# A change to a kernel

A Trainium2 kernel in raw Bass. Each change is traced through the code before it is run; then its result is given, and at the end why.

## The inputs

From the reference program:

~~~python
kernel_name = 'mk_xattn_ffn_d1_seqx_r8_d5d75f'
~~~

The reference program's inputs, by name, type and shape:

~~~text
x: float32 [8, 56, 128]
ctx_1024: float32 [8, 1500, 128]
L0_xattn_Wq: float32 [128, 1024]
L0_xattn_Wk: float32 [128, 1024]
L0_xattn_Wv: float32 [128, 1024]
L0_xattn_Wo: float32 [1024, 128]
L0_ffn_phi_w: float32 [2048, 128]
L0_ffn_phi_b: float32 [2048]
L0_ffn_expert_w: float32 [64, 128, 128]
L0_ffn_expert_b: float32 [64, 128]
~~~

## The kernel

This version passes the check below. Parts that the changes do not touch are left out, as marked.

~~~python
from contextlib import ExitStack
import concourse.bass as bass
from concourse import mybir
F32 = mybir.dt.float32
F32R = mybir.dt.float32r
ALU = mybir.AluOpType
ACT = mybir.ActivationFunctionType
AX = mybir.AxisListType
def xattn_softmoe_kernel(
    nc: bass.Bass,
    x: bass.AP,
    ctx_1024: bass.AP,
# ... lines 13 to 21 left out
):
    B, T, D = x.shape
    M = ctx_1024.shape[1]
    INNER = Wq.shape[1]
    DH = 64
    HEADS = INNER // DH
    ROWS = HEADS * T
    NT = ROWS // 128
    NC = 12
    CK = M // NC
    KB = 3
    KW = M // KB
    CPB = NC // KB
    PAIRS = B // 2
    PT = 2 * T
# ... lines 37 to 39 left out
    N_EXP, _, H = expert_w.shape
    SLOTS = phi_w.shape[0]
    P_SLOT = SLOTS // N_EXP
    NS = SLOTS // 128
    EPT = 128 // P_SLOT
    NQ = TOK // PT
    LC = SLOTS // 512
    BW = 256
    BR = SLOTS // BW
    assert ROWS == NT * 128 and NT == 7 and M == NC * CK and KW <= 512 and D == 128
# ... lines 50 to 53 left out
    def wait(eng, sem, value):
        if isinstance(value, int) and value <= 0:
            return
        eng.wait_ge(sem, value)
    with ExitStack() as ctx:
        def sem(name):
            return ctx.enter_context(nc.semaphore(name))
        def sb(name, shape, dt=F32):
            return ctx.enter_context(nc.sbuf_tensor(name, shape, dt))
        scores = ctx.enter_context(nc.psum_tensor("scores", [128, KB, 512], F32))
        turned = ctx.enter_context(nc.psum_tensor("turned", [128, 2, 512], F32))
        acc = ctx.enter_context(nc.psum_tensor("acc", [128, 512], F32))
        misc = ctx.enter_context(nc.psum_tensor("misc", [128, 2, 512], F32))
# ... lines 67 to 69 left out
        x_sb = sb("x_sb", [PT, NQ, D])
        b_hl = sb("b_hl", [128, BW], F32R)
        pick = sb("pick", [128, BR], F32R)
        x2n = sb("x2n", [PT, NQ, D])
        xnT = sb("xnT", [D, TOK])
        x2nT = yT = xnT
        phiT = sb("phiT", [D, SLOTS])
# ... lines 77 to 81 left out
        def at(name, shape, dt, address):
            return nc.alloc_sbuf_tensor_at(name, shape, dt, offset=address)
# ... lines 84 to 88 left out
        def take(name, shape, dt=F32):
            address = place[0]
            place[0] += (nbytes(shape) + 31) // 32 * 32
            return at(name, shape, dt, address), address
        pT_h, pT_h_at = take("pT_h", [128, NP, NC, 128], F32R)
        pT_l, pT_l_at = take("pT_l", [128, NP, NC, 128], F32R)
        TILE = nbytes([1, NC, 128])
        prob0, prob_at = take("prob0", [128, M])
        prob = [prob0, take("prob1", [128, M])[0]]
        ctx_nh0, n0_at = take("ctx_nh0", [CK, NC, D], F32R)
        ctx_nl0, _ = take("ctx_nl0", [CK, NC, D], F32R)
# ... lines 100 to 110 stand in the diff
        qk_raw, _ = take("qk_raw", [D, HEADS, T])
        ctx_nh, ctx_nl, ctx_th, ctx_tl = [ctx_nh0, ctx_nh1], [ctx_nl0, ctx_nl1], [ctx_th0, ctx_th1], [ctx_tl0, ctx_tl1]
        qk_h, qk_l = [qk_h0, qk_h1], [qk_l0, qk_l1]
        wqk, wqk_at = take("wqk", [D, HEADS, D])
        wvo, _ = take("wvo", [D, HEADS, D])
        oT, oT_at = take("oT", [D, 2, HEADS, T])
        oT_cols = oT[:, :, :, :].rearrange("p b h t -> p b (h t)")
        rbc, rbc_at = take("rbc", [128, 384])
        small, _ = take("small", [128, 36])
        bankmax = small[:, 0:2 * KB].rearrange("p (u k) -> p u k", u=2)
        negmax, den, rden = small[:, 6:8], small[:, 8:22], small[:, 22:36]
        half_stat, _ = take("half_stat", [PT, P_SLOT])
# ... lines 123 to 129 stand in the diff
        KB4 = 4096
        wq_sb = at("wq_sb", [D, INNER], F32, pT_h_at)
        wk_sb = at("wk_sb", [D, INNER], F32, pT_h_at + KB4)
        wqT = at("wqT", [128, HEADS // 2, D], F32, pT_h_at + 2 * KB4)
        wkT = at("wkT", [128, HEADS // 2, D], F32, pT_h_at + 3 * KB4)
        xn = at("xn", [PT, NQ, D], F32, pT_h_at + 4 * KB4)
        wv_sb = at("wv_sb", [D, INNER], F32, pT_h_at + 3 * TILE)
        wo_sb = at("wo_sb", [128, HEADS // 2, D], F32, pT_h_at + 3 * TILE + KB4)
        wvT = at("wvT", [128, HEADS // 2, D], F32, pT_h_at + 3 * TILE + 2 * KB4)
        KB8 = 8192
        phi_sb = at("phi_sb", [128, NS, D], F32, phi_at)
        b_raw = at("b_raw", [128, BW], F32, disp0_at)
        logit = [logit0, logit1, at("logit2", [PT, SLOTS], F32, t0_at), at("logit3", [PT, SLOTS], F32, t1_at + KB8)]
# ... lines 143 to 148 stand in the diff
        cmax = [at(f"cmax{q}", [PT, P_SLOT], F32, stats_at[q] + 256) for q in range(NQ)]
        csum = cmax
        combT = at("combT", [128, NS, TOK], F32, pT_h_at)
        ew = at("ew", [D, N_EXP, H], F32, pT_l_at)
        eb = at("eb", [128, NS, H], F32, n0_at)
        xt = at("xt", [128, NS, D], F32, disp0_at)
        xtT = at("xtT", [128, NS, 128], F32, wqk_at)
        yt = at("yt", [128, NS, H], F32, raw_at)
        out_sb = at("out_sb", [PT, NQ, D], F32, oT_at + 2048)
        xt_st = at("xt_st", [128, NS, 6], F32, rbc_at)
        xt_mv = at("xt_mv", [128, NS, 2], F32, rbc_at + 384)
        xt_var = at("xt_var", [128, NS], F32, rbc_at + 512)
        xt_rs = at("xt_rs", [128, NS], F32, rbc_at + 576)
        xt_nb = at("xt_nb", [128, NS], F32, rbc_at + 640)
# ... lines 163 to 172 left out
        ln_rs = sem("ln_rs")
        xn_ready = sem("xn_ready")
        setup_pe = sem("setup_pe")
        setup_act = sem("setup_act")
        setup_dve = sem("setup_dve")
        ctx0_in = [sem(f"ctx0_in{k}") for k in range(KB)]
        ctx_in = sem("ctx_in")
# ... lines 180 to 185 stand in the diff
        qk_hi = sem("qk_hi")
        qk_lo = sem("qk_lo")
        qkb_hi = sem("qkb_hi")
        qkb_lo = sem("qkb_lo")
        scores_pe = sem("scores_pe")
        bmax_dve = sem("bmax_dve")
        negmax_dve = sem("negmax_dve")
# ... lines 193 to 214 left out
        phi_cp = sem("phi_cp")
# ... lines 216 to 221 left out
        logit_act = sem("logit_act")
        dmax_dve = sem("dmax_dve")
        cmax_dve = sem("cmax_dve")
        dsub_pool = sem("dsub_pool")
# ... lines 226 to 252 left out
        nb_pool = sem("nb_pool")
        tanh_act = sem("tanh_act")
        xtT_pe = sem("xtT_pe")
        xtT_act = sem("xtT_act")
        yt_pe = sem("yt_pe")
        yt_dve = sem("yt_dve")
        y2_pe = sem("y2_pe")
# ... lines 260 to 265 stand in the diff
        def bank(k):
            return [scores[:, 0, :], scores[:, 1, :], scores[:, 2, :], turned[:, 0, :],
                    turned[:, 1, :], acc[:, :], misc[:, 0, :], misc[:, 1, :]][k]
        RING = (T0, T1, S1, S2)
        LOGIT_BANKS = ((M0, M0, M1, M0), (M0, M0, M1, M0), (M0, M1, M0, M1), RING)
        SLOT_BANKS = (S0, ACC, M1, M0)
        def blocks4(ap, w=128):
# ... lines 273 to 275 left out
        LAST = PAIRS - 1
        HALF = SLOTS // 2
        QUARTER = SLOTS // 4
        EPB = N_EXP // LC
        PARTS = ((0, LAST), (LAST, NQ))
        block = ctx.enter_context(nc.Block())
        @block.sync
        def _(sp):
            sp.dma_start(x_sb[:, :, :], x_v).then_inc(x_in, 16)
            for k in range(KB):
# ... lines 286 to 294 stand in the diff
                row = rden_row[grp].rearrange("r t -> (r t)")[0:128 * w]
                sp.wait_ge(rden_dve, n)
                sp.dma_start(row.rearrange("(r t) -> r t", t=w), rden[:, a * NT + t0:a * NT + t1]).then_inc(rden_out, 16)
# ... lines 298 to 303 stand in the diff
                sp.dma_start(b_raw[p:p + BR, :], phi_b.rearrange("(c e) -> c e", c=BR)).then_inc(bias_in, 16)
            sp.dma_start(phi_sb[:, :, :], phi_w.rearrange("(k p) d -> p k d", p=128)).then_inc(phi_in, 16)
            for b in range(B):
                if b > 0:
                    spread_rden(NG * b, (b + 1) % 2, 2)
                spread_rden(NG * b + 1, b % 2, 0)
                if b + 2 < B:
                    load_ctx(b + 2)
                spread_rden(NG * b + 2, b % 2, 1)
            sp.wait_ge(pv_pe, NG * (B - 1))
            eb_v = expert_b.rearrange("(k n) h -> n k h", n=EPT)
            for n in range(EPT):
                sp.dma_start(eb[n * P_SLOT:(n + 1) * P_SLOT, :, :],
                             eb_v[n].partition_broadcast(P_SLOT)).then_inc(eb_in, 16)
            sp.wait_ge(pv_pe, NG * B)
            sp.dma_start(ew[:, :, :], expert_w.rearrange("n d h -> d n h")).then_inc(ew_in, 16)
            for part, (q0, q1) in enumerate(PARTS):
                sp.wait_ge(out_dve, part + 1)
                sp.dma_start(out_v[:, q0:q1, :], out_sb[:, q0:q1, :]).then_inc(stored, 16)
            sp.wait_ge(stored, 16 * len(PARTS))
        @block.gpsimd
        def _(pool):
            gp = nc.gpsimd
            gp.memset(ident[:, :], 0.0).then_inc(zeroed, 1)
            gp.memset(zero[:, :], 0.0).then_inc(zeroed, 1)
            gp.memset(neghalf[:, :], -0.5).then_inc(zeroed, 1)
            pool.wait_ge(zeroed, 3)
            gp.affine_select(out=ident[:, :], in_=ident[:, :], compare_op=ALU.not_equal,
# ... lines 332 to 334 left out
            gp.tensor_tensor(pick[:, :], ident[:, 0:BR], ident[:, 32:32 + BR], ALU.add).then_inc(pick_ready, 1)
            def split_ctx(b, a, first=False):
                if first:
                    for k in range(KB):
                        pool.wait_ge(ctx0_in[k], 16)
                else:
                    pool.wait_ge(ctx_in, 16 * b)
                wait(pool, pv_pe, NG * (b - 1))
                gp.tensor_tensor(ctx_nh[a][:, :, :].rearrange("p j d -> p (j d)"),
                                 ctx_raw[:, :, :].rearrange("p j d -> p (j d)"),
                                 zero[0:CK, :].broadcast_to([CK, NC * D]), ALU.add).then_inc(nat_hi, 1)
# ... lines 346 to 351 stand in the diff
                gp.tensor_tensor(qk_h[1][:, :, :].rearrange("p h t -> p (h t)"),
                                 qk_raw[:, :, :].rearrange("p h t -> p (h t)"),
                                 zero[:, :].broadcast_to([D, ROWS]), ALU.add).then_inc(qkb_hi, 1)
                pool.wait_ge(qkb_hi, i + 1)
                gp.tensor_tensor(qk_l[1][:, :, :], qk_raw[:, :, :],
                                 qk_h[1][:, :, :].bitcast(F32), ALU.subtract).then_inc(qkb_lo, 1)
            def root(n, q0, q1):
                pool.wait_ge(ln_var, n + 1)
                gp.tensor_tensor(lnrs[:, q0:q1], lnvar[:, q0:q1], neghalf[0:PT, q0:q1],
                                 ALU.pow).then_inc(ln_rs, 1)
            def by_expert(ap):
# ... lines 363 to 368 stand in the diff
            def dispatch_scale(q):
                pool.wait_ge(drec_dve, q + 1)
                gp.tensor_tensor(by_expert(disp[q]), by_expert(disp[q]),
                                 dsum[q][:, :].unsqueeze(2).broadcast_to([PT, N_EXP, P_SLOT]),
                                 ALU.mult).then_inc(disp_pool, 1)
            def combine_scale(q, end=SLOTS):
                pool.wait_ge(crec_dve, q + 1)
                part = comb[q][:, 0:end].rearrange("p (n s) -> p n s", s=P_SLOT)
                gp.tensor_tensor(part, part,
                                 csum[q][:, :].unsqueeze(1).broadcast_to([PT, end // P_SLOT, P_SLOT]),
                                 ALU.mult).then_inc(comb_pool, 1)
            def combine_shift(q, n0=0, n1=N_EXP):
                pool.wait_ge(cmax_dve, q + 1)
                if q == LAST:
                    pool.wait_ge(last_dsub, LC)
                gp.tensor_tensor(by_expert(comb[q])[:, n0:n1, :], by_expert(logit[q])[:, n0:n1, :],
                                 cmax[q][:, :].unsqueeze(1).broadcast_to([PT, n1 - n0, P_SLOT]),
                                 ALU.subtract).then_inc(csub_pool, 1)
            def last_scale(c):
                e0, e1 = EPB * c, EPB * c + EPB
                pool.wait_ge(last_drec, c + 1)
                gp.tensor_tensor(by_expert(disp[LAST])[:, e0:e1, :], by_expert(disp[LAST])[:, e0:e1, :],
                                 dsum[LAST][:, e0:e1].unsqueeze(2).broadcast_to([PT, EPB, P_SLOT]),
                                 ALU.mult).then_inc(last_disp, 1)
            def slot_root(r):
                pool.wait_ge(mv_dve, r + 1)
                ks = slice(4 * r, 4 * r + 4)
                gp.tensor_scalar(xt_nb[:, ks], xt_mv[:, ks, 0], -1.0, None, ALU.mult)
                gp.tensor_scalar(xt_var[:, ks], xt_mv[:, ks, 1], EPS, None, ALU.add).then_inc(var_pool, 1)
                pool.wait_ge(var_pool, r + 1)
                gp.tensor_tensor(xt_rs[:, ks], xt_var[:, ks], neghalf[:, 0:4], ALU.pow).then_inc(rs_pool, 1)
                pool.wait_ge(rs_pool, r + 1)
                gp.tensor_tensor(xt_nb[:, ks], xt_nb[:, ks], xt_rs[:, ks], ALU.mult).then_inc(nb_pool, 1)
# ... lines 402 to 408 stand in the diff
            pool.wait_ge(bias_hi, 1)
# ... lines 410 to 430 stand in the diff
            dispatch_scale(1)
            combine_scale(1)
            dispatch_shift(2)
            combine_shift(2)
            dispatch_scale(2)
            root(4, 3, 4)
            pool.wait_ge(x2n_dve, 4)
# ... lines 438 to 443 left out
            slot_root(1)
            combine_shift(LAST, 0, N_EXP // 2)
            slot_root(2)
            combine_shift(LAST, N_EXP // 2, N_EXP)
            slot_root(3)
            combine_scale(LAST, QUARTER)
        @block.tensor
# ... lines 451 to 461 stand in the diff
            def make_qk(i, r, m):
                for c in range(4):
                    last = mm(misc[:, m, PT * c:PT * c + PT], wqk[:, 4 * r + c, :],
                              xnT[:, bass.ds(i * PT, PT)], start=True, stop=True)
                last.then_inc(qk_pe, 1)
            def turn_weight(w, half, k):
# ... lines 468 to 473 left out
                for c in range(4):
                    j = r // 2 * 4 + c
                    last = mm(bank(k)[:, 128 * c:128 * c + 128], wT[p:p + DH, j, :],
                              right[p:p + DH, j, :], start=True, stop=True)
                last.then_inc(setup_pe, 1)
            pe.wait_ge(ident_ready, 1)
# ... lines 480 to 496 stand in the diff
            pe.wait_ge(setup_act, 2)
            head_products(wqT, wkT, 2, T0)
            pe.wait_ge(setup_act, 3)
            pe.wait_ge(setup_dve, 4)
            pe.wait_ge(ctxT_lo, 2)
            make_qk(0, 0, 0)
            pe.wait_ge(ctxT_lo, 3)
            make_qk(0, 1, 1)
            def make_scores(g, a, t):
                wait(pe, exp_act, g)
                rows = slice(128 * t, 128 * t + 128)
                hi = qk_h[a][:, :, :].rearrange("p h t -> p (h t)")[:, rows]
                lo = qk_l[a][:, :, :].rearrange("p h t -> p (h t)")[:, rows]
                for k in range(KB):
                    o = scores[:, k, 0:KW]
                    keys = slice(KW * k, KW * k + KW)
                    mm(o, hi, ctx_th[a][:, keys], start=True, stop=False)
                    mm(o, hi, ctx_tl[a][:, keys], start=False, stop=False)
                    mm(o, lo, ctx_th[a][:, keys], start=False, stop=True).then_inc(scores_pe, 1)
            def turn_probs(g, u, k):
                m = (KB * u + k) % 2
                wait(pe, pT_lo, KB * g + k - 1)
# ... lines 519 to 525 left out
            def context_product(b, grp, chunks, by_bank=False):
# ... lines 527 to 531 left out
                if chunks[0] == 0:
                    if not by_bank:
                        pe.wait_ge(pT_lo, KB * (b * NT + t1))
                    pe.wait_ge(ctx_nat, b + 1)
                    wait(pe, oT_dve, NG * b + grp)
                for j in chunks:
                    if by_bank and j % CPB == 0:
                        pe.wait_ge(pT_lo, KB * (b * NT + t1 - 1) + j // CPB + 1)
# ... lines 540 to 542 left out
                    last = mm(o, ctx_nl[a][:, j, :], hi, start=False, stop=(j == NC - 1))
                if chunks[-1] == NC - 1:
                    last.then_inc(pv_pe, 1)
            def spread_last_rden():
                t0, t1 = GROUPS[2]
                for t in range(t0, t1):
                    last = tr(misc[:, 0, 128 * (t - t0):128 * (t - t0) + 128],
                              rden[:, NT + t:NT + t + 1].broadcast_to([128, 128]), ident[:, :])
                last.then_inc(rbc_pe, 1)
            def project(r):
                for h in range(8 * r, 8 * r + 8):
                    last = mm(misc[:, 1, 0:PT].rearrange("p (b t) -> p b t", b=2), wvo[:, h, :],
# ... lines 555 to 560 left out
            def turn_y(q, k):
                pe.wait_ge(y_act, q + 1)
                tr(bank(k)[0:PT, 0:D], yT[:, PT * q:PT * q + PT], ident[:, :]).then_inc(yturn_pe, 1)
# ... lines 564 to 574 left out
            def mid_step(b, t):
# ... lines 576 to 578 left out
                    turn_phi(0, M0)
                if b in (4, 6) and t == 0:
                    pe.wait_ge(logit_act, LC * q + 2)
                    logits(q, 3)
                if b in (2, 4, 6) and t == 6:
                    turn_y((b - 2) // 2, M1)
                if b in (3, 5, 7) and t == 1:
# ... lines 586 to 605 stand in the diff
                    else:
                        wait(pe, x2nT_act, i)
                    make_qk(i + 1, t - 2, 1)
                if b == 2 and t <= 2:
                    if t == 0:
                        pe.wait_ge(qk_lo, 4 * (i + 1))
                    else:
# ... lines 613 to 619 stand in the diff
                    pe.wait_ge(pick_ready, 1)
                    logits(i - 1, 0)
                if b in (3, 5) and t == 5:
                    pe.wait_ge(logit_act, LC * (i - 1) + 1)
                    logits(i - 1, 1)
                if b in (3, 5) and t == 6:
                    pe.wait_ge(qk_lo, 4 * (i + 1) + 4)
# ... lines 627 to 629 left out
                if b == B - 1 and t == 3:
                    pe.wait_ge(logit_act, 2 * LC + 2)
                    logits(2, 3)
                if a == 0 and b > 0 and t == 4:
                    pe.wait_ge(oT_dve, NG * b)
                    if b == 2:
                        pe.wait_ge(phi_cp, LC)
                    else:
                        pe.wait_ge(logit_act, LC * q + 3)
# ... lines 639 to 641 left out
            def share(b, t):
                if t == 0:
                    return (b - 1, 1, range(6, NC)) if b > 0 else None
                if t <= 2:
                    return (b - 1, 2, range(6 * t - 6, 6 * t)) if b > 0 else None
                if t == 6:
                    return (b, 1, range(6)) if b < B - 1 else (b, 1, range(NC))
                if b == 0:
                    return (b, 0, range(6 * t - 24, 6 * t - 18)) if t > 3 else None
                return (b, 0, range(4 * t - 12, 4 * t - 8))
            def half(b, first=False):
                i, a = b // 2, b % 2
                for t in range(NT):
                    g = b * NT + t
# ... lines 656 to 662 stand in the diff
                        pe.wait_ge(qk_lo, i * 4 + rounds_of_qk(t))
                    make_scores(g, a, t)
                    if before:
                        turn_probs(g - 1, u, 0)
                        turn_probs(g - 1, u, 1)
                    mid_step(b, t)
                    if first:
                        if t == 0:
# ... lines 671 to 674 left out
                            pe.wait_ge(setup_dve, 5)
                            pe.wait_ge(qk_lo, 1)
                            make_qk(0, 2, 0)
                        if t == 1:
                            pe.wait_ge(setup_act, 5)
                            turn_weight(wv_sb, 1, ACC)
                            pe.wait_ge(qk_lo, 2)
                            make_qk(0, 3, 1)
                        if t == 2:
                            pe.wait_ge(setup_dve, 6)
# ... lines 685 to 702 stand in the diff
                        context_product(part[0], part[1], part[2][0:-1])
                    if before:
                        turn_probs(g - 1, u, 2)
                    if part:
                        context_product(part[0], part[1], part[2][-1:])
                    if not first:
                        end_step(b, t)
            for b in range(B):
                half(b, first=(b == 0))
# ... lines 712 to 719 left out
            def turn_comb(q):
                pe.wait_ge(comb_pool, q + 1)
                for r in range(4):
# ... lines 723 to 726 left out
                    elif q == 2:
                        pe.wait_ge(logit_act, 3 * LC + r + 1)
                    elif q == LAST:
# ... lines 730 to 738 left out
            pe.wait_ge(logit_act, 2 * LC + 3)
# ... lines 740 to 743 left out
            context_product(B - 1, 2, range(CPB, NC), by_bank=True)
            turn_comb(0)
            pe.wait_ge(logit_act, 3 * LC)
# ... lines 747 to 757 left out
            for c in range(LC):
# ... lines 759 to 779 left out
            def experts(r):
                pe.wait_ge(xtT_act, r + 1)
                for k in range(4 * r, 4 * r + 4):
                    for e in range(EPT):
                        p = slice(P_SLOT * e, P_SLOT * e + P_SLOT)
# ... lines 785 to 787 left out
            def combine(part, r):
                pe.wait_ge(yt_dve, max(r, part) + 1)
                q0, q1 = PARTS[part]
                for k in range(4 * r, 4 * r + 4):
                    for q in range(q0, q1):
                        last = mm(bank(SLOT_BANKS[part])[0:PT, H * (q - q0):H * (q - q0) + H],
# ... lines 794 to 815 left out
        def _(act):
            act.dma_start(wq_sb[:, :], Wq).then_inc(wq_in, 16)
            act.dma_start(wk_sb[:, :], Wk).then_inc(wk_in, 16)
            act.dma_start(wv_sb[:, :], Wv).then_inc(wvo_in, 16)
            act.dma_start(wo_sb[:, :, :], Wo.rearrange("(j p) n -> p j n", p=128)).then_inc(wvo_in, 16)
            act.wait_ge(ln_var, 1)
            nc.scalar.activation(lnvar[:, :], lnvar[:, :], ACT.Sqrt).then_inc(ln_std, 1)
            def copy_out(n, dst, k, scale=None):
                act.wait_ge(setup_pe, n)
# ... lines 825 to 833 stand in the diff
                    wait(act, qkb_lo, i)
                both = misc[:, m, 0:4 * PT].rearrange("p (h b t) -> p b h t", h=4, b=2)
                nc.scalar.copy(qk_raw[:, 4 * r:4 * r + 4, :], both[:, 1])
                nc.scalar.copy(qk_h[0][:, 4 * r:4 * r + 4, :], both[:, 0]).then_inc(qk_hi, 1)
            def hi_probs(g, u, t, k):
                act.wait_ge(turned_pe, KB * g + (k + 1))
                nc.scalar.copy(pT_h[0:CK, PLACES[g // NT % 2][t], CPB * k:CPB * k + CPB, :],
                               turned[0:CK, (KB * u + k) % 2, :].rearrange("p (c r) -> p c r", c=CPB)
                               ).then_inc(pT_hi, 1)
            def exp_tile(g, u, a, t):
                act.wait_ge(negmax_dve, g + 1)
                nc.scalar.activation(prob[u][:, :].rearrange("p (k w) -> p k w", k=KB), scores[:, :, 0:KW],
                                     ACT.Exp, bias=negmax[:, u:u + 1],
                                     accum_out=den[:, a * NT + t:a * NT + t + 1]).then_inc(exp_act, 1)
            def copy_y(q):
                act.wait_ge(y_pe, q + 1)
                nc.scalar.copy(yT[:, PT * q:PT * q + PT], misc[:, 1, 0:PT]).then_inc(y_act, 1)
            def copy_last_rbc():
                act.wait_ge(rbc_pe, 1)
                act.wait_ge(oT_dve, NG * B - 1)
                nc.scalar.copy(rbc[:, 0:256], misc[:, 0, 0:256]).then_inc(rbc_act, 1)
            def copy_phi(n, k):
                act.wait_ge(phi_pe, n + 1)
                nc.scalar.copy(phiT[:, 512 * n:512 * n + 512], bank(k)).then_inc(phi_cp, 1)
            def copy_x2nT(q, k):
                act.wait_ge(x2nT_pe, q + 1)
                nc.scalar.copy(x2nT[:, PT * q:PT * q + PT], bank(k)[:, 0:PT]).then_inc(x2nT_act, 1)
            def copy_logits(q, c):
                act.wait_ge(logit_pe, LC * q + c + 1)
                if q == LAST:
                    act.wait_ge(last_dsub, c + 1)
                nc.scalar.copy(logit[q][:, 512 * c:512 * c + 512],
                               bank(LOGIT_BANKS[q][c])[0:PT, :]).then_inc(logit_act, 1)
            def copy_combT(q):
                for r in range(4):
                    act.wait_ge(combT_pe, 4 * q + r + 1)
                    nc.scalar.copy(combT[:, 4 * r:4 * r + 4, PT * q:PT * q + PT],
# ... lines 871 to 874 left out
            def last_dispatch_exp(c):
                cols = slice(512 * c, 512 * c + 512)
                act.wait_ge(last_dsub, c + 1)
                nc.scalar.activation(disp[LAST][:, cols], disp[LAST][:, cols], ACT.Exp).then_inc(last_dexp, 1)
# ... lines 879 to 881 left out
            def mid_step(b, t):
# ... lines 883 to 887 left out
                if b in (5, 7) and t == 0:
                    combine_exp((b - 5) // 2)
                if b in (3, 5, 7) and t == 1:
                    copy_x2nT((b - 3) // 2, M1)
                if b == B - 1 and t == 2:
                    copy_logits(2, 0)
                if b == B - 1 and t == 3:
# ... lines 895 to 902 stand in the diff
                    copy_phi(t + 1, M1)
                if b in (3, 5) and t >= 4:
                    copy_logits(i - 1, t - 4)
                if b == B - 1 and t == 2:
                    copy_logits(2, 1)
                if b == B - 1 and t == 3:
                    copy_logits(2, 3)
# ... lines 910 to 915 left out
            def half(b, first=False):
                i, a = b // 2, b % 2
                for t in range(NT):
# ... lines 919 to 926 left out
                        hi_probs(g - 1, 1 - u, (t - 1) % NT, 1)
                        hi_probs(g - 1, 1 - u, (t - 1) % NT, 2)
                    if first:
                        if t == 0:
                            copy_out(10, wvT[:, 0:4, :], ACC)
                            hi_qk(0, 2, 0)
                        if t == 1:
# ... lines 934 to 952 stand in the diff
            copy_out(8, wqk[:, 8:16:2, :], T0, SCALE)
            for b in range(B):
                half(b, first=(b == 0))
            G = B * NT
            hi_probs(G - 1, 1, NT - 1, 0)
            hi_probs(G - 1, 1, NT - 1, 1)
            copy_last_rbc()
# ... lines 960 to 979 left out
            def copy_xtT(r):
                act.wait_ge(xtT_pe, r + 1)
                nc.scalar.copy(xtT[:, 4 * r:4 * r + 4, :], blocks4(bank(RING[r]))).then_inc(xtT_act, 1)
# ... lines 983 to 993 left out
        def _(dve):
# ... lines 995 to 1008 left out
            def layernorm_apply(n, src, dst, q0, q1, done):
                dve.wait_ge(ln_rs, n + 1)
                for q in range(q0, q1):
                    s = v.tensor_scalar(dst[:, q, :], src[:, q, :], lnmv[:, q, 0:1], lnrs[:, q:q + 1],
                                        ALU.subtract, ALU.mult)
                s.then_inc(done, 1)
            dve.wait_ge(x_in, 16)
            layernorm(0, x_sb, 0, NQ)
            layernorm_apply(0, x_sb, xn, 0, NQ, xn_ready)
            def copy_out(n, dst, k, scale=None):
                dve.wait_ge(setup_pe, n)
# ... lines 1020 to 1030 stand in the diff
                hs = slice(4 * r, 4 * r + 4)
                v.tensor_tensor(qk_l[0][:, hs, :], both[:, 0], qk_h[0][:, hs, :].bitcast(F32),
                                ALU.subtract).then_inc(qk_lo, 1)
            def row_max(g, u):
                for k in range(KB):
                    dve.wait_ge(scores_pe, KB * g + (k + 1))
                    m = v.tensor_reduce(bankmax[:, u, k:k + 1], scores[:, k, 0:KW], AX.X, ALU.max)
# ... lines 1038 to 1041 left out
            def lo_probs(g, u, t, k):
                dve.wait_ge(pT_hi, KB * g + (k + 1))
                dst = slice(CPB * k, CPB * k + CPB)
                place = PLACES[g // NT % 2][t]
                v.tensor_tensor(pT_l[0:CK, place, dst, :],
                                turned[0:CK, (KB * u + k) % 2, :].rearrange("p (c r) -> p c r", c=CPB),
                                pT_h[0:CK, place, dst, :].bitcast(F32), ALU.subtract).then_inc(pT_lo, 1)
            def invert(b, grp):
                t0, t1 = GROUPS[grp]
                tiles = slice(b % 2 * NT + t0, b % 2 * NT + t1)
                dve.wait_ge(exp_act, b * NT + t1)
                v.reciprocal(rden[:, tiles], den[:, tiles]).then_inc(rden_dve, 1)
            def normalise(b, grp):
# ... lines 1055 to 1064 left out
                if a == 0 and grp == 0:
                    wait(dve, y_pe, b // 2)
# ... lines 1067 to 1069 left out
            def residual(q):
                dve.wait_ge(yturn_pe, q + 1)
                v.tensor_tensor(x_sb[:, q, :], x_sb[:, q, :], misc[0:PT, 1, 0:D], ALU.add).then_inc(x1_dve, 1)
# ... lines 1073 to 1078 left out
            def dispatch_max(q, part):
                dve.wait_ge(logit_act, LC * q + 2 * part + 2)
                half_n = slice(N_EXP // 2 * part, N_EXP // 2 * part + N_EXP // 2)
                v.tensor_reduce(dmax[q][:, half_n], by_expert(logit[q][:, :])[:, half_n, :], AX.X,
                                ALU.max).then_inc(dmax_dve, 1)
            def combine_max_part(q, part):
                dve.wait_ge(logit_act, LC * (q + 1))
                dst = half_stat if part else cmax[q]
                v.tensor_reduce(dst[:, :], by_slot(logit[q][:, HALF * part:HALF * part + HALF]), AX.X,
                                ALU.max).then_inc(cmax_part, 1)
                if part:
                    dve.wait_ge(cmax_part, 2 * (q + 1))
                    v.tensor_tensor(cmax[q][:, :], cmax[q][:, :], half_stat[:, :], ALU.max).then_inc(cmax_dve, 1)
            def combine_max(q):
                dve.wait_ge(logit_act, LC * (q + 1))
                v.tensor_reduce(cmax[q][:, :], by_slot(logit[q][:, :]), AX.X, ALU.max).then_inc(cmax_dve, 1)
            def dispatch_sum(q, part):
                dve.wait_ge(dexp_act, q + 1)
                half_n = slice(N_EXP // 2 * part, N_EXP // 2 * part + N_EXP // 2)
                v.tensor_reduce(dsum[q][:, half_n], by_expert(disp[q][:, :])[:, half_n, :], AX.X,
                                ALU.add).then_inc(dsum_dve, 1)
                if part:
                    dve.wait_ge(dsum_dve, 2 * (q + 1))
                    v.reciprocal(dsum[q][:, :], dsum[q][:, :]).then_inc(drec_dve, 1)
            def combine_sum_part(q, part):
                dve.wait_ge(cexp_act, q + 1)
                dst = half_stat if part else csum[q]
                v.tensor_reduce(dst[:, :], by_slot(comb[q][:, HALF * part:HALF * part + HALF]), AX.X,
                                ALU.add).then_inc(csum_part, 1)
                if part:
# ... lines 1109 to 1117 left out
            def last_part(c):
                cols, experts = slice(512 * c, 512 * c + 512), slice(EPB * c, EPB * c + EPB)
                return (by_expert(bank(LOGIT_BANKS[LAST][c])[0:PT, :]), by_expert(disp[LAST][:, cols]),
                        dmax[LAST][:, experts], dsum[LAST][:, experts])
            def last_shift(c):
                lg, dp, mx, _ = last_part(c)
                dve.wait_ge(logit_pe, LC * LAST + c + 1)
                v.tensor_reduce(mx, lg, AX.X, ALU.max).then_inc(last_dmax, 1)
                dve.wait_ge(last_dmax, c + 1)
                v.tensor_tensor(dp, lg, mx.unsqueeze(2).broadcast_to([PT, EPB, P_SLOT]),
                                ALU.subtract).then_inc(last_dsub, 1)
            def last_sum(c):
                _, dp, _, sm = last_part(c)
# ... lines 1131 to 1159 left out
            def half(b, first=False):
                i, a = b // 2, b % 2
                for t in range(NT):
                    g = b * NT + t
                    u = g % 2
                    if t == 1 and not first:
                        normalise(b - 1, 1)
                    if t == 3 and not first:
                        normalise(b - 1, 2)
                    if t == 6:
                        normalise(b, 0)
                    row_max(g, u)
                    if g > 0:
                        lo_probs(g - 1, 1 - u, (t - 1) % NT, 0)
                    if t == 0 and not first:
                        invert(b - 1, 2)
                    if t == 2:
# ... lines 1177 to 1184 stand in the diff
                    if g > 0:
                        lo_probs(g - 1, 1 - u, (t - 1) % NT, 1)
                        lo_probs(g - 1, 1 - u, (t - 1) % NT, 2)
                    if first:
                        if t == 0:
                            copy_out(9, wqk[:, 9:16:2, :], T1, SCALE)
                            lo_qk(0, 2, 0)
                        if t == 1:
                            copy_out(11, wvT[:, 4:8, :], ACC)
# ... lines 1194 to 1212 stand in the diff
            for b in range(B):
                half(b, first=(b == 0))
            G = B * NT
            invert(B - 1, 2)
            normalise(B - 1, 1)
            lo_probs(G - 1, 1, NT - 1, 0)
            lo_probs(G - 1, 1, NT - 1, 1)
# ... lines 1220 to 1226 left out
            def slot_stats(r):
                ks = slice(4 * r, 4 * r + 4)
# ... lines 1229 to 1269 left out
            for part, (q0, q1) in enumerate(PARTS):
                dve.wait_ge(y2_pe, part + 1)
                v.tensor_tensor(out_sb[:, q0:q1, :], x_sb[:, q0:q1, :],
                                bank(SLOT_BANKS[part])[0:PT, 0:D * (q1 - q0)].rearrange("p (q d) -> p q d", d=D),
                                ALU.add).then_inc(out_dve, 1)
_INS = ['x', 'ctx_1024', 'L0_xattn_Wq', 'L0_xattn_Wk', 'L0_xattn_Wv', 'L0_xattn_Wo',
# ... lines 1276 to 1295 left out
~~~

## The check

Each version is built for the chip and then run in the instruction-level simulator with its race detector on. The run must end, and the outputs must be finite and agree with the reference within bounds. A version can fail by a data race, a semaphore race, a deadlock, NaN or inf, wrong values, a read of memory that it has not written, or a refusal by the build. The simulator fills memory that was never written with NaN and refuses most reads of bytes that still belong to an earlier tile. The race detector takes semaphore waits and drains, with what follows from them, as order. Queue order serves between TensorE's matmuls and transposes, except in the row-tile case below; on another engine it does not order a compute instruction's write after an earlier compute instruction's read, whatever the distance. It also counts as data races, when nothing orders them, two engines on one PSUM bank and 32-partition quadrant, reads included; two matmuls from different row tiles of one tiling mode into one bank and quadrant; and two Pool instructions in which different Q7 cores both read or both write the same 16 partitions, the cores being counted from each operand's start partition. A wait on an engine's compute instruction covers its earlier compute instructions. Most reads of SBUF or PSUM bytes last written under another tensor's name are refused, padding included.

## Change 1, to the kernel above

~~~diff
--- before.py
+++ after.py
@@ -100,11 +100,11 @@
         ctx_nh1, n1_at = take("ctx_nh1", [CK, NC, D], F32R)
         ctx_nl1, _ = take("ctx_nl1", [CK, NC, D], F32R)
         ctx_th1, t1_at = take("ctx_th1", [D, M], F32R)
-        ctx_tl1, _ = take("ctx_tl1", [D, M], F32R)
+        ctx_tl1, tl1_at = take("ctx_tl1", [D, M], F32R)
         qk_h1, _ = take("qk_h1", [D, HEADS, T], F32R)
         qk_l1, _ = take("qk_l1", [D, HEADS, T], F32R)
         ctx_th0, t0_at = take("ctx_th0", [D, M], F32R)
-        ctx_tl0, _ = take("ctx_tl0", [D, M], F32R)
+        ctx_tl0, tl0_at = take("ctx_tl0", [D, M], F32R)
         qk_h0, _ = take("qk_h0", [D, HEADS, T], F32R)
         qk_l0, _ = take("qk_l0", [D, HEADS, T], F32R)
         ctx_raw, raw_at = take("ctx_raw", [CK, NC, D])
@@ -123,7 +123,7 @@
         rden_row = nc.dram_tensor("rden_row", [NG, 128, 3], F32, kind="Internal").ap()
         logit0, phi_at = take("logit0", [PT, SLOTS])
         disp0, disp0_at = take("disp0", [PT, SLOTS])
-        logit1, _ = take("logit1", [PT, SLOTS])
+        logit1, logit1_at = take("logit1", [PT, SLOTS])
         _, stat0_at = take("stat0", [PT, 96])
         _, stat1_at = take("stat1", [PT, 96])
         assert place[0] <= nc.sbuf_usable_end
@@ -143,6 +143,11 @@
         disp = [disp0, at("disp1", [PT, SLOTS], F32, wqk_at), at("disp2", [PT, SLOTS], F32, t0_at + KB8),
                 at("disp3", [PT, SLOTS], F32, t1_at)]
         comb = logit
+        ctx_tf = [at("ctx_tf0", [D, M], F32, tl0_at), at("ctx_tf1", [D, M], F32, tl1_at)]
+        BLK = 32
+        NB = -(-M // BLK)
+        blocks_at = [None] + [disp0_at + 1024] * 4 + [logit1_at] * 2 + [wqk_at]
+        ctx_blk = [blocks_at[b] and at(f"ctx_blk{b}", [D, NB, BLK], F32, blocks_at[b]) for b in range(B)]
         stats_at = [stat0_at, stat1_at, t0_at + 2 * KB8, t0_at + 2 * KB8 + 384]
         dmax = [at(f"dmax{q}", [PT, N_EXP], F32, stats_at[q]) for q in range(NQ)]
         dsum = dmax
@@ -180,6 +185,9 @@
         ctx_nat = sem("ctx_nat")
         nat_hi = sem("nat_hi")
         ctxT_pe = sem("ctxT_pe")
+        blk_in = sem("blk_in")
+        ctxT_dve = sem("ctxT_dve")
+        last_blk = sem("last_blk")
         ctxT_hi = sem("ctxT_hi")
         ctxT_lo = sem("ctxT_lo")
         qk_pe = sem("qk_pe")
@@ -260,6 +268,15 @@
         out_dve = sem("out_dve")
         stored = sem("stored")
         ctx_v = ctx_1024.rearrange("b (p j) d -> b p j d", j=NC)
+        ctx_c = ctx_1024.rearrange("b (j p) d -> b p j d", j=NC)
+        def load_blocks(eng, b):
+            for e in range(D // BLK):
+                cols = slice(BLK * e, BLK * e + BLK)
+                whole = ctx_1024[b, 0:BLK * (NB - 1), cols].rearrange("(n k) d -> k n d", k=BLK)
+                eng.dma_start(ctx_blk[b][cols, 0:NB - 1, :], whole).then_inc(blk_in, 16)
+                eng.dma_start(ctx_blk[b][cols, NB - 1, :], ctx_1024[b, M - BLK:M, cols]).then_inc(blk_in, 16)
+        def blocks_loaded(b):
+            return 16 * 2 * (D // BLK) * b
         x_v = x.rearrange("(q b) t d -> (b t) q d", b=2)
         out_v = out.rearrange("(q b) t d -> (b t) q d", b=2)
         S0, S1, S2, T0, T1, ACC, M0, M1 = range(8)
@@ -286,9 +303,9 @@
                 chunks = slice(CPB * k, CPB * k + CPB)
                 sp.dma_start(ctx_raw[:, chunks, :], ctx_v[0][:, chunks, :]).then_inc(ctx0_in[k], 16)
             def load_ctx(b):
-                sp.wait_ge(ctxT_pe, KB * b)
+                sp.wait_ge(ctxT_pe, KB)
                 sp.wait_ge(ctx_nat, b)
-                sp.dma_start(ctx_raw[:, :, :], ctx_v[b]).then_inc(ctx_in, 16)
+                sp.dma_start(ctx_raw[:, :, :], ctx_c[b]).then_inc(ctx_in, 16)
             def spread_rden(n, a, grp):
                 t0, t1 = GROUPS[grp]
                 w = t1 - t0
@@ -298,6 +315,7 @@
                 sp.wait_ge(rden_out, 16 * n)
                 wait(sp, oT_dve, n - 1)
                 sp.dma_start(rbc[:, 0:128 * w], row.partition_broadcast(128)).then_inc(rbc_in, 16)
+            load_blocks(sp, 1)
             load_ctx(1)
             sp.wait_ge(bias_zero, 1)
             for p in (0, 32):
@@ -346,6 +364,11 @@
                 pool.wait_ge(nat_hi, b + 1)
                 gp.tensor_tensor(ctx_nl[a][:, :, :], ctx_raw[:, :, :],
                                  ctx_nh[a][:, :, :].bitcast(F32), ALU.subtract).then_inc(ctx_nat, 1)
+            def lo_ctx(b):
+                pool.wait_ge(ctxT_hi, KB + b)
+                a = b % 2
+                gp.tensor_tensor(ctx_tl[a][:, :], ctx_tf[a][:, :], ctx_th[a][:, :].bitcast(F32),
+                                 ALU.subtract).then_inc(ctxT_lo, 1)
             def split_qk(i):
                 pool.wait_ge(qk_lo, 4 * (i + 1))
                 wait(pool, scores_pe, KB * 2 * NT * i)
@@ -363,6 +386,8 @@
                 return ap[:, :].rearrange("p (n s) -> p n s", n=N_EXP)
             def dispatch_shift(q):
                 pool.wait_ge(dmax_dve, 2 * (q + 1))
+                if q == 1:
+                    pool.wait_ge(ctxT_dve, B - 1)
                 gp.tensor_tensor(by_expert(disp[q]), by_expert(logit[q]),
                                  dmax[q][:, :].unsqueeze(2).broadcast_to([PT, N_EXP, P_SLOT]),
                                  ALU.subtract).then_inc(dsub_pool, 1)
@@ -402,7 +427,6 @@
             gp.memset(b_raw[:, :], 0.0).then_inc(bias_zero, 1)
             split_ctx(0, 0, first=True)
             split_qk(0)
-            split_ctx(1, 1)
             pool.wait_ge(bias_in, 32)
             gp.tensor_tensor(b_hl[:, :], b_raw[:, :], zero[:, :].broadcast_to([128, BW]),
                              ALU.add).then_inc(bias_hi, 1)
@@ -410,21 +434,29 @@
             gp.tensor_tensor(b_hl[32:64, :], b_raw[32:64, :], b_hl[32:64, :].bitcast(F32),
                              ALU.subtract).then_inc(bias_lo, 1)
             pool.wait_ge(bias_lo, 1)
+            lo_ctx(1)
+            split_ctx(1, 1)
+            lo_ctx(2)
             split_ctx(2, 0)
             split_qk(1)
+            lo_ctx(3)
             split_ctx(3, 1)
             root(1, 0, 1)
+            lo_ctx(4)
             split_ctx(4, 0)
             split_qk(2)
             dispatch_shift(0)
+            lo_ctx(5)
             split_ctx(5, 1)
             combine_shift(0)
             root(2, 1, 2)
+            lo_ctx(6)
             split_ctx(6, 0)
             dispatch_scale(0)
             split_qk(3)
             combine_scale(0)
             dispatch_shift(1)
+            lo_ctx(7)
             split_ctx(7, 1)
             combine_shift(1)
             root(3, 2, 3)
@@ -451,11 +483,8 @@
         def _(pe):
             mm = nc.tensor.matmul
             tr = nc.tensor.transpose
-            def turn_ctx(b, k, m, first=False):
-                if first:
-                    pe.wait_ge(ctx0_in[k], 16)
-                else:
-                    pe.wait_ge(ctx_in, 16 * b)
+            def turn_ctx(k, m):
+                pe.wait_ge(ctx0_in[k], 16)
                 for c in range(CPB):
                     last = tr(misc[:, m, CK * c:CK * c + CK], ctx_raw[:, CPB * k + c, :], ident[0:CK, 0:CK])
                 last.then_inc(ctxT_pe, 1)
@@ -480,17 +509,17 @@
             pe.wait_ge(wq_in, 16)
             turn_weight(wq_sb, 0, S0)
             turn_weight(wq_sb, 1, S1)
-            turn_ctx(0, 0, 1, first=True)
+            turn_ctx(0, 1)
             pe.wait_ge(xn_ready, 1)
             for q in range(NQ):
                 last = tr(bank(ACC)[:, PT * q:PT * q + PT], xn[:, q, :], ident[0:PT, 0:PT])
             last.then_inc(setup_pe, 1)
-            turn_ctx(0, 1, 0, first=True)
+            turn_ctx(1, 0)
             pe.wait_ge(wk_in, 16)
             turn_weight(wk_sb, 0, S2)
             turn_weight(wk_sb, 1, T0)
             pe.wait_ge(ctxT_lo, 1)
-            turn_ctx(0, 2, 1, first=True)
+            turn_ctx(2, 1)
             pe.wait_ge(setup_dve, 3)
             head_products(wqT, wkT, 0, T1)
             head_products(wqT, wkT, 1, ACC)
@@ -586,20 +615,13 @@
                     turn_x2n((b - 3) // 2, M1)
                 if b == B - 1 and t == 2:
                     pe.wait_ge(x2nT_act, 3)
+                    pe.wait_ge(logit_act, 2 * LC)
                     logits(2, 0)
                 if b == B - 1 and t == 3:
                     pe.wait_ge(logit_act, 2 * LC + 1)
                     logits(2, 2)
             def end_step(b, t):
                 i, a, q = b // 2, b % 2, (b - 4) // 2
-                if 1 <= t <= 3 and b < B - 1:
-                    if t > 1:
-                        pe.wait_ge(ctxT_lo, KB * (b + 1) + t - 1)
-                    elif b == 2:
-                        pe.wait_ge(phi_cp, 1)
-                    elif b in (4, 6):
-                        pe.wait_ge(logit_act, LC * (q + 1))
-                    turn_ctx(b + 1, t - 1, 0)
                 if a == 1 and 2 <= t <= 5 and b < B - 1:
                     if t > 2:
                         pe.wait_ge(qk_lo, 4 * (i + 1) + t - 2)
@@ -613,7 +635,7 @@
                         pe.wait_ge(phi_cp, t + 1)
                     turn_phi(t + 1, M1)
                 if b in (3, 5) and t == 4:
-                    pe.wait_ge(ctxT_lo, KB * (b + 2))
+                    wait(pe, logit_act, LC * (i - 1))
                     pe.wait_ge(x2nT_act, i)
                     pe.wait_ge(phi_cp, LC)
                     pe.wait_ge(bias_lo, 1)
@@ -656,7 +678,7 @@
                     before = g > 0
                     u = (g + 1) % 2
                     if t == 0:
-                        pe.wait_ge(ctxT_lo, KB * (b + 1))
+                        pe.wait_ge(ctxT_lo, KB + b)
                         if a == 1:
                             pe.wait_ge(qkb_lo, i + 1)
                     if a == 0:
@@ -685,18 +707,13 @@
                             head_products(wvT, wo_sb, 0, ACC)
                             pe.wait_ge(qk_lo, 3)
                             head_products(wvT, wo_sb, 2, M0)
-                            pe.wait_ge(qk_lo, 4)
-                            turn_ctx(1, 0, 1)
                         if t == 3:
                             pe.wait_ge(setup_act, 6)
                             head_products(wvT, wo_sb, 1, ACC)
-                            pe.wait_ge(setup_dve, 7)
-                            turn_ctx(1, 1, 0)
-                            pe.wait_ge(ctxT_lo, KB + 1)
+                            pe.wait_ge(qk_lo, 4)
                             head_products(wvT, wo_sb, 3, M1)
                         if t == 4:
                             pe.wait_ge(setup_dve, 8)
-                            turn_ctx(1, 2, 1)
                             pe.wait_ge(setup_act, 7)
                     part = share(b, t)
                     if part:
@@ -825,9 +842,18 @@
                 if scale:
                     return nc.scalar.mul(dst, blocks4(bank(k)), scale).then_inc(setup_act, 1)
                 return nc.scalar.copy(dst, blocks4(bank(k))).then_inc(setup_act, 1)
-            def hi_ctx(b, a, k, m):
-                act.wait_ge(ctxT_pe, KB * b + (k + 1))
-                nc.scalar.copy(ctx_th[a][:, KW * k:KW * k + KW], misc[:, m, 0:KW]).then_inc(ctxT_hi, 1)
+            def hi_ctx0(k, m):
+                act.wait_ge(ctxT_pe, k + 1)
+                nc.scalar.copy(ctx_th[0][:, KW * k:KW * k + KW], misc[:, m, 0:KW]).then_inc(ctxT_hi, 1)
+            def hi_ctx(b):
+                act.wait_ge(ctxT_dve, b)
+                nc.scalar.copy(ctx_th[b % 2][:, :], ctx_tf[b % 2][:, :]).then_inc(ctxT_hi, 1)
+            def next_blocks(b):
+                if b == B - 1:
+                    act.wait_ge(qk_pe, 4 * PAIRS)
+                else:
+                    act.wait_ge(ctxT_dve, b - 1)
+                load_blocks(act, b)
             def hi_qk(i, r, m):
                 act.wait_ge(qk_pe, i * 4 + (r + 1))
                 if r == 0:
@@ -895,8 +921,12 @@
                     copy_logits(2, 2)
             def end_step(b, t):
                 i, a, q = b // 2, b % 2, (b - 4) // 2
-                if 1 <= t <= 3 and b < B - 1:
-                    hi_ctx(b + 1, 1 - a, t - 1, 0)
+                if t == 4 and b < B - 1:
+                    hi_ctx(b + 1)
+                if t == 4 and b < B - 3:
+                    next_blocks(b + 2)
+                if (b, t) == (B - 3, 6):
+                    next_blocks(B - 1)
                 if a == 1 and 2 <= t <= 5 and b < B - 1:
                     hi_qk(i + 1, t - 2, 1)
                 if b == 2 and t <= 2:
@@ -934,19 +964,18 @@
                             hi_qk(0, 3, 1)
                         if t == 2:
                             copy_out(12, wvo[:, 0:8:2, :], ACC)
-                            hi_ctx(1, 1, 0, 1)
                         if t == 3:
                             copy_out(14, wvo[:, 1:8:2, :], ACC)
-                            hi_ctx(1, 1, 1, 0)
                         if t == 4:
-                            hi_ctx(1, 1, 2, 1)
+                            hi_ctx(1)
+                            next_blocks(2)
                     else:
                         end_step(b, t)
             copy_out(2, wqT[:, 4:8, :], S1)
-            hi_ctx(0, 0, 0, 1)
-            hi_ctx(0, 0, 1, 0)
+            hi_ctx0(0, 1)
+            hi_ctx0(1, 0)
             copy_out(5, wkT[:, 4:8, :], T0)
-            hi_ctx(0, 0, 2, 1)
+            hi_ctx0(2, 1)
             copy_out(6, wqk[:, 0:8:2, :], T1, SCALE)
             hi_qk(0, 0, 0)
             hi_qk(0, 1, 1)
@@ -1020,11 +1049,22 @@
                 if scale:
                     return v.tensor_scalar(dst, blocks4(bank(k)), scale, None, ALU.mult).then_inc(setup_dve, 1)
                 return v.tensor_copy(dst, blocks4(bank(k))).then_inc(setup_dve, 1)
-            def lo_ctx(b, a, k, m):
-                dve.wait_ge(ctxT_hi, KB * b + (k + 1))
+            def lo_ctx0(k, m):
+                dve.wait_ge(ctxT_hi, k + 1)
                 cols = slice(KW * k, KW * k + KW)
-                v.tensor_tensor(ctx_tl[a][:, cols], misc[:, m, 0:KW], ctx_th[a][:, cols].bitcast(F32),
+                v.tensor_tensor(ctx_tl[0][:, cols], misc[:, m, 0:KW], ctx_th[0][:, cols].bitcast(F32),
                                 ALU.subtract).then_inc(ctxT_lo, 1)
+            def turn_blocks(b, part):
+                dst = ctx_tf[b % 2]
+                if part == 0:
+                    dve.wait_ge(blk_in, blocks_loaded(b))
+                    v.transpose(dst[:, M - BLK:M], ctx_blk[b][:, NB - 1, :]).then_inc(last_blk, 1)
+                n0, n1 = 16 * part, min(16 * part + 16, NB - 1)
+                if part == 2:
+                    dve.wait_ge(last_blk, b)
+                m = v.transpose(dst[:, BLK * n0:BLK * n1], ctx_blk[b][:, n0:n1, :].rearrange("p n d -> p (n d)"))
+                if part == 2:
+                    m.then_inc(ctxT_dve, 1)
             def lo_qk(i, r, m):
                 dve.wait_ge(qk_hi, i * 4 + (r + 1))
                 both = misc[:, m, 0:4 * PT].rearrange("p (h b t) -> p b h t", h=4, b=2)
@@ -1177,8 +1217,8 @@
                         invert(b, 0)
                     if t == 5:
                         invert(b, 1)
-                    if 2 <= t <= 4 and b < B - 1 and not first:
-                        lo_ctx(b + 1, 1 - a, t - 2, 0)
+                    if 1 <= t <= 3 and b < B - 1:
+                        turn_blocks(b + 1, t - 1)
                     if a == 1 and 3 <= t <= 6 and b < B - 1:
                         lo_qk(i + 1, t - 3, 1)
                     ffn_step(b, t)
@@ -1194,19 +1234,15 @@
                             lo_qk(0, 3, 1)
                         if t == 2:
                             copy_out(13, wvo[:, 8:16:2, :], M0)
-                            lo_ctx(1, 1, 0, 1)
                         if t == 3:
-                            lo_ctx(1, 1, 1, 0)
                             copy_out(15, wvo[:, 9:16:2, :], M1)
-                        if t == 4:
-                            lo_ctx(1, 1, 2, 1)
             copy_out(1, wqT[:, 0:4, :], S0)
-            lo_ctx(0, 0, 0, 1)
+            lo_ctx0(0, 1)
             dve.wait_ge(setup_pe, 3)
             v.tensor_copy(xnT[:, :], bank(ACC)[:, 0:TOK]).then_inc(setup_dve, 1)
-            lo_ctx(0, 0, 1, 0)
+            lo_ctx0(1, 0)
             copy_out(4, wkT[:, 0:4, :], S2)
-            lo_ctx(0, 0, 2, 1)
+            lo_ctx0(2, 1)
             copy_out(7, wqk[:, 1:8:2, :], ACC, SCALE)
             lo_qk(0, 0, 0)
             lo_qk(0, 1, 1)
~~~

### Trace

1. The diff in order:
 - Names tl1_at, tl0_at, logit1_at; no space change.
 - ctx_tf0/1 alias the ctx_tl bytes; ctx_blk1..4 at disp0_at+1024, 5 and 6 at logit1_at, 7 at wqk_at.
 - Semaphores blk_in, ctxT_dve, last_blk.
 - ctx_c view and load_blocks, blocks_loaded.
 - SP: load_ctx waits ctxT_pe 3 and uses ctx_c; load_blocks(sp, 1).
 - Pool: lo_ctx; the ctxT_dve wait in dispatch_shift(1); split_ctx(1) moved later.
 - PE: turn_ctx only for batch 0; bank M0/M1 waits changed; the t = 0 wait is ctxT_lo KB+b.
 - ACT: hi_ctx0, hi_ctx, next_blocks. DVE: lo_ctx0, turn_blocks.

2. Shapes. Seven 128-row tiles and wqk's 16 heads give T = 56 and PT = 112. mid_step indices give B = 8, PAIRS = 4, LC = 4, SLOTS = 2048. M = 12·CK with KW ≤ 512, so M ≤ 1536 and NB ≤ 48. A ctx_blk is at most 6144 bytes. 1024+6144 = 7168 fits disp0's 8192; logit1 and wqk have 8192 each. b_raw holds 256·4 = 1024 bytes at disp0_at, so it ends where ctx_blk begins.

3. Is the transpose right? load_blocks puts x[32n+k, 32e+d] at partition 32e+k, block n, column d. The Trainium skill (VectorE: DVE Perf Modes) states that this engine transposes independent 32×32 blocks, so dst[32e+d, 32n+k] receives that element: dimension by key. Parts cover n = 0..15, 16..31, 32..NB-2, and the tail writes M-32..M-1. If M is not a multiple of 32, the tail overlaps part 2 with equal data, and `dve.wait_ge(last_blk, b)` orders the two writes. All M columns are written. Part widths are multiples of 32.

4. Key order against the values. Columns are now natural keys for b ≥ 1, and probability chunk j covers keys CK·j+p. `ctx_c` is "(j p)", so ctx_raw[p, j] is key CK·j+p. Batch 0 keeps ctx_v with the transposes of the same ctx_raw. Both pairings agree.

5. blk_in counts. Each batch has 4·2 DMAs of 16, that is 128. DVE waits 128·b. Can a later batch fill the count? next_blocks(b) waits ctxT_dve b-1, after DVE consumed the previous blocks. For b = 7 it waits only qk_pe 16, but ACT passed hi_ctx(6), thus ctxT_dve 6, at (5,4), before (5,6). One batch is in flight at a time, and the full count is awaited, as required for DMA completion.

6. Reuse of block bytes. Load 2 at ACT t = 4 of batch 0 waits ctxT_dve 1; loads 3, 4, 5, 6 come at (1,4), (2,4), (3,4), (4,4). disp0 is written by dispatch_shift(0), behind lo_ctx(4), which waits ctxT_hi 7, from hi_ctx(4), which waits ctxT_dve 4: block 4 is read by then. logit1 is first written at (5,4) by copy_logits(1,0), behind hi_ctx(6) on ACT. wqk is last read by make_qk(3,3) at (5,5), the 16th qk_pe; block 7 waits for 16. disp1 waits ctxT_dve 7. All closed.

7. ctx_tf. turn_blocks(b+1) at t = 1 comes after row_max of (b,1), which waited for scores later than all of batch b-1, the last reader of that ctx_tl and ctx_th. ACT copies ctx_tf after ctxT_dve b. Pool subtracts in place, same offset per element, after ctxT_hi 3+b. Batch 0 gives ctxT_hi 3 and each later batch one, so b = 1 waits 4 and b = 7 waits 10. ctx_tf bytes are last written as ctx_tf when read; PE reads ctx_tl, written as ctx_tl by Pool. PE waits ctxT_lo 3+b: 3 from DVE, then one per batch, chained in order through ACT. Pool touches only SBUF and starts at partition 0.

8. ctx_raw. PE reads it only for batch 0, three ctxT_pe increments. load_ctx(b) waits for these and ctx_nat b, which is after both Pool reads of batch b-1. Closed.

9. PSUM. Was a removed wait guarding M0 or M1? At t = 2, head product 2 into M0 waits qk_lo 3. At t = 3, product 3 into M1 now waits qk_lo 4, which frees make_qk(0,3). setup_dve 8 at t = 4 covers both DVE copies. logits(0,0) at (3,4) into M0 waits phi_cp 4. logits(1,0) at (5,4) waits logit_act 4, covering M0's logits(0,3). logits(2,0) at (7,2) waits logit_act 8, covering logits(1,3). The removed turns were the other M0 users there.

10. Does SP block itself? In batch 0 spread_rden(1) precedes load_ctx(2), so normalise(0,0) at t = 6 is fed. load_ctx(2) waits ctx_nat 2, from split_ctx(1) after lo_ctx(1), after ACT t = 4. It does not need the later spread. The bias DMAs are issued earlier, so Pool's bias_in wait closes. For b = 1, split_ctx(2) needs pv_pe 3, reached at (1,2), with lo_ctx(2) fed at (1,4). Closed.

11. Pool is now needed earlier: lo_ctx(b) before (b,0). lo_ctx(5) stands behind dispatch_shift(0), which needs dmax_dve 2; logits(0,3) is made at (4,0), leaving batch 4. lo_ctx(6) stands behind combine_shift(0) and root(2), whose result x2n PE needs by (5,1). combine_exp(0) at (5,0) needs combine_shift(0), behind split_ctx(5) with pv_pe 12, reached at (4,2). No cycle.

12. dispatch_shift(1) waits ctxT_dve 7, signalled by DVE at (6,3). DVE needs blk_in 896, issued at (5,6), and no printed line makes it need Pool's dispatch 1. logits(1,3) itself is made only at (6,0). lo_ctx(7) needs hi_ctx(7) at (6,4). combine_exp(1) at (7,0) follows split_ctx(7), with pv_pe 18 reached at (6,2). The steps holding dispatch_exp and DVE's sums are left out, so their place cannot be checked.

13. Forecast: no printed line gives a fault. The riskiest new access is block 7 and disp1 in wqk's bytes, closed by `act.wait_ge(qk_pe, 4 * PAIRS)` and `pool.wait_ge(ctxT_dve, B - 1)`. The remaining risk is a cycle through the omitted feed-forward steps. The expectation is a pass.

Verdict before the run: it passes the check (chance of passing: 85 in 100).

### Result

The version passed the check. It also gave the right result on a Trainium2 chip.

## Why change 1 passed

A near version failed with a data race:

~~~text
RaceCondition: Single-core race (core 0)
READ(ctx_blk7_101) without proper synchronization with prior op WRITE(disp1_90) which is Pool instruction #48, but this READ is only synchronized with Pool instructions through #43.
Prior Instruction I-384 :  PL TensorTensor wait:S[dmax_dve]>=4 out=[dt.float32@disp1_90_set:[[2048, 112], [1, 2048]]] in=[dt.float32@logit1_75_set:[[2048, 112], [1, 2048]], dt.float32@dmax1_103_set:[[64, 112], [1, 64], [0, 32]]] op=AluOpType.subtract  update:S[dsub_pool]++1
Current Instruction I-5179 : DVE StreamTranspose out=[dt.float32@ctx_tf1_94_set+512:[[1500, 128], [1, 512]]] in=[dt.float32@ctx_blk7_101_set+512:[[1504, 128], [1, 512]]] 
~~~

From that version to this one:

~~~diff
--- before.py
+++ after.py
@@ -387,4 +387,6 @@
             def dispatch_shift(q):
                 pool.wait_ge(dmax_dve, 2 * (q + 1))
+                if q == 1:
+                    pool.wait_ge(ctxT_dve, B - 1)
                 gp.tensor_tensor(by_expert(disp[q]), by_expert(logit[q]),
                                  dmax[q][:, :].unsqueeze(2).broadcast_to([PT, N_EXP, P_SLOT]),
~~~

The riskiest place is `wqk_at`, which holds `wqk`, then `ctx_blk7`, then `disp1`. On the incoming side, `act.wait_ge(qk_pe, 4 * PAIRS)` holds the load until all 16 weight rounds are done. On the outgoing side, DVE reads the block in `turn_blocks(7, 0..2)` at steps (6,1) to (6,3), while Pool's `dispatch_shift(1)` overwrites the same bytes.

The near version had only `pool.wait_ge(dmax_dve, 2 * (q + 1))`, printed in the message as `S[dmax_dve]>=4`. That count says that the maxima of `logit1` are taken, not that the block has been turned. The message pairs the Pool write of `disp1` with the DVE read at `ctx_blk7_101_set+512`, 512 columns wide. That read is `turn_blocks(7, 1)`: n0 = 16, and 32·16 = 512.

The added `pool.wait_ge(ctxT_dve, B - 1)` waits for 7. Only part 2 of each batch increments `ctxT_dve`, and a wait on an engine's compute instruction covers its earlier compute instructions, so every read of block 7 precedes the write. That rule is the check's, and the addresses come from the code. The wait adds no cycle: DVE reaches count 7 at (6,3) from a load issued at (5,6), and Pool's `lo_ctx(7)` comes afterwards.

The trace in hindsight. The forecast was right. Steps 6 and 12 decided it: step 6 pairs `wqk`, block 7 and `disp1` with the two waits, and step 12 tests the added wait for a cycle. The message gives the shapes that step 2 only bounded: M = 1500, so NB = 47 and a block row is 1504·4 = 6016 bytes, within the stated 6144. It also shows PT = 112 and SLOTS = 2048. Step 12 left the place of the dispatch exponentials and sums open because those lines are left out; the completed run settles that they close no cycle. The overlapping tail of step 3 and the key pairing of step 4 agree with the right values, in the simulator and on the chip.

To carry over. When a new buffer borrows bytes between two existing tenants, check a wait on each side: one for the old tenant's last read before the load, and one for the new buffer's last read before the next tenant's first write. A wait for the next tenant's own input does not give the second where the new buffer's last read comes after that input is made, as here.
